# A change to a kernel

A Trainium2 kernel in raw Bass. Each change is traced through the code before it is run; then its result is given, and at the end why.

## The inputs

From the reference program:

~~~python
kernel_name = 'mk_perceiver_d1_seqx_r8_dd0bd0'
~~~

The reference program's inputs, by name, type and shape:

~~~text
x: float32 [32, 64, 128]
ctx_512: float32 [32, 1601, 64]
L0_xattn_ln1_g: float32 [128]
L0_xattn_ln1_b: float32 [128]
L0_xattn_ln2_g: float32 [128]
L0_xattn_ln2_b: float32 [128]
L0_xattn_a1_wq: float32 [16, 128, 32]
L0_xattn_a1_wk: float32 [16, 128, 32]
L0_xattn_a1_wv: float32 [16, 128, 32]
L0_xattn_a1_li1_w: float32 [512, 128]
L0_xattn_a1_li1_b: float32 [128]
L0_xattn_a1_lnx_g: float32 [128]
L0_xattn_a1_lnx_b: float32 [128]
L0_xattn_a1_lny_g: float32 [128]
L0_xattn_a1_lny_b: float32 [128]
L0_xattn_a1_ln3_g: float32 [128]
L0_xattn_a1_ln3_b: float32 [128]
L0_xattn_a1_li2_w: float32 [128, 512]
L0_xattn_a1_li2_b: float32 [512]
L0_xattn_a1_li3_w: float32 [512, 128]
L0_xattn_a1_li3_b: float32 [128]
L0_xattn_a2_wq: float32 [16, 128, 32]
L0_xattn_a2_wk: float32 [16, 64, 32]
L0_xattn_a2_wv: float32 [16, 64, 32]
L0_xattn_a2_li1_w: float32 [512, 128]
L0_xattn_a2_li1_b: float32 [128]
L0_xattn_a2_lnx_g: float32 [128]
L0_xattn_a2_lnx_b: float32 [128]
L0_xattn_a2_lny_g: float32 [64]
L0_xattn_a2_lny_b: float32 [64]
L0_xattn_a2_ln3_g: float32 [128]
L0_xattn_a2_ln3_b: float32 [128]
L0_xattn_a2_li2_w: float32 [128, 512]
L0_xattn_a2_li2_b: float32 [512]
L0_xattn_a2_li3_w: float32 [512, 128]
L0_xattn_a2_li3_b: float32 [128]
L0_attn_Wq: float32 [128, 128]
L0_attn_bq: float32 [128]
L0_attn_Wk1: float32 [128, 128]
L0_attn_bk1: float32 [128]
L0_attn_Wv: float32 [128, 128]
L0_attn_bv: float32 [128]
L0_attn_Wk2: float32 [128, 128]
L0_attn_bk2: float32 [128]
L0_attn_Wp: float32 [128, 128]
L0_attn_bp: float32 [128]
L0_ffn_shared_w1: float32 [256, 128]
L0_ffn_shared_w2: float32 [128, 256]
L0_ffn_expert_w1: float32 [8, 256, 128]
L0_ffn_expert_w2: float32 [8, 128, 256]
L0_ffn_router_w: float32 [8, 128]
L0_ffn_ln_gamma: float32 [128]
L0_ffn_ln_beta: float32 [128]
~~~

## The kernel

This version passes the check below. Parts that the changes do not touch are left out, as marked.

~~~python
from contextlib import ExitStack
import concourse.bass as bass
from concourse import mybir
F32 = mybir.dt.float32
F16 = mybir.dt.float16
ALU = mybir.AluOpType
ACT = mybir.ActivationFunctionType
AX = mybir.AxisListType
P = 128
B, S, C = 32, 64, 128
T, CY = 1601, 64
H, D = 16, 32
TOK = B * S
GROUPS = 4
GB = B // GROUPS
GT = GB * S // P
GN = GB * S
FF = 4 * C
FT = FF // P
# ... lines 20 to 28 left out
HB = 4
HS = H * S
class Chain:
    def __init__(self, eng, sem, base):
        self.eng, self.sem, self.base, self.n = eng, sem, base, 0
    def __call__(self, ins):
        self.n += 1
        ins.then_inc(self.sem, 1)
        self.eng.wait_ge(self.sem, self.base + self.n)
def spread(ap, shape):
    return ap.unsqueeze(len(ap.shape)).broadcast_to(shape)
def perceiver_kernel(nc, a, out):
    with ExitStack() as whole:
        def sb(name, shape, dt=F32, scope=whole):
            return scope.enter_context(nc.sbuf_tensor(name, shape, dt))
        ps = whole.enter_context(nc.psum_tensor("banks", [P, 8, 512], F32))
# ... lines 45 to 55 left out
        rows = ["xattn_ln1_g", "xattn_ln1_b", "xattn_ln2_g", "xattn_ln2_b", "xattn_a1_li1_b", "xattn_a1_li3_b",
# ... lines 57 to 62 left out
        w["query_fold"] = sb("query_fold", [P, H, 2, CY])
        w["value_fold"] = sb("value_fold", [P, H // 2, C])
# ... lines 65 to 67 left out
        w["before"] = sb("before", [P, P])
# ... lines 69 to 71 left out
        w["later"] = sb("later", [P, S])
# ... lines 73 to 75 left out
        w["s2"] = sb("s2", [P, NX])
        w["router"] = sb("router", [P, NE])
        w["iota_down"] = sb("iota_down", [P, NE])
# ... lines 79 to 86 stand in the diff
                latent_self_attention(nc, a, w, ps, lambda n, s, d=F32: sb("self_" + n, s, d, inner))
        w["attended"] = sb("attended", [P, B, 512])
        with ExitStack() as inner:
            cross_attention(nc, a, w, ps, lambda n, s, d=F32: sb("cross_" + n, s, d, inner))
        with ExitStack() as inner:
            finish_tokens(nc, a, out, w, ps, lambda n, s, d=F32: sb("fin_" + n, s, d, inner))
# ... lines 93 to 106 stand in the diff
        low2 = sb("low2", [P, NX, FE])
        half1 = sb("half1", [P, 2 * NX])
        half2 = sb("half2", [P, NX])
# ... lines 110 to 118 left out
        attn_in, ffn_in, vec_in, rest_in = sem("attn_in"), sem("ffn_in"), sem("vec_in"), sem("rest_in")
# ... lines 120 to 122 left out
        filled, by_act, by_dve = sem("filled"), sem("by_act"), sem("by_dve")
        attn_n = [0]
        ffn_n = [0]
        vec_n = [0]
# ... lines 127 to 141 stand in the diff
                sp.dma_start(x[:, :, :], a["x"].rearrange("(i b) s c -> (b s) i c", b=2)).then_inc(x_in, 16)
                for n in ("L0_xattn_ln1_g", "L0_xattn_ln1_b"):
                    sp.dma_start(w["row"][:, w["row_of"][n], :], a[n].partition_broadcast(P)).then_inc(ln1_in, 16)
# ... lines 145 to 153 stand in the diff
                sp.dma_start(w2[:, 1:, :], a["L0_ffn_expert_w2"].rearrange("e d f -> d e f")).then_inc(ffn_in, 16)
                sp.dma_start(router_rows[:, :], a["L0_ffn_router_w"]).then_inc(ffn_in, 16)
                ffn_n[0] = 80
                for n in ("a1", "a2"):
                    sp.dma_start(w["li2"][n][:, :], a[f"L0_xattn_{n}_li2_w"]).then_inc(rest_in, 16)
                    sp.dma_start(w["li3"][n][:, :, :], a[f"L0_xattn_{n}_li3_w"].rearrange("(k p) c -> p k c", p=P)).then_inc(rest_in, 16)
                    rest_n[0] += 32
                for k, n in enumerate(("Wq", "Wk1", "Wv", "Wk2")):
                    sp.dma_start(w["qkvz"][:, k, :], a["L0_attn_" + n]).then_inc(rest_in, 16)
                    rest_n[0] += 16
                sp.dma_start(w["wp"][:, :], a["L0_attn_Wp"]).then_inc(rest_in, 16)
                rest_n[0] += 16
                for n in ("a1", "a2"):
                    for f in range(FT):
                        src = a[f"L0_xattn_{n}_li2_b"][P * f:P * f + P]
                        sp.dma_start(w["li2_b"][n][:, f:f + 1], src.unsqueeze(1)).then_inc(rest_in, 16)
                        rest_n[0] += 16
                for n, i in w["row_of"].items():
                    if n in ("L0_xattn_ln1_g", "L0_xattn_ln1_b"):
                        continue
                    sp.dma_start(w["row"][:, i, :], a[n].partition_broadcast(P)).then_inc(rest_in, 16)
                    rest_n[0] += 16
                for k, n in enumerate(("bq", "bk1", "bv", "bk2")):
                    sp.dma_start(w["qkvz_b"][:, k, :], a["L0_attn_" + n].partition_broadcast(P)).then_inc(rest_in, 16)
                    rest_n[0] += 16
                sp.wait_ge(rest_in, rest_n[0])
            @block.scalar
            def _(act):
                for n, i in w["vec_of"].items():
                    src = a[n]
# ... lines 184 to 200 stand in the diff
                    elif kind == "value_fold":
                        dst = w["value_fold"][:, :, :].rearrange("p (q r) c -> p q r c", r=4)[:, :, k, :]
                        last = act.copy(dst, bank[:, 0:2 * C].rearrange("p (k c) -> p k c", k=2))
                    elif kind == "turn_x":
                        last = act.copy(w["xqT"][:, 4 * P * k:4 * P * k + 4 * P], bank)
                    elif kind == "router":
                        last = act.copy(w["router"][:, :], bank[:, 0:NE])
# ... lines 208 to 210 left out
                    last.then_inc(by_act, 1)
            @block.gpsimd
            def _(pool):
# ... lines 214 to 239 left out
                step(pool.memset(w["later"][:, :], 1.0))
                for p0 in (0, S):
# ... lines 242 to 247 stand in the diff
            def _(dve):
                step = Chain(dve, dve_steps, 0)
                dve.wait_ge(x_in, 16)
                step(norms.on_vector(dve, step, 0, 0, n0, x))
                dve.wait_ge(attn_in, attn_n[0])
# ... lines 253 to 257 left out
                def ternary(wide_w, low, scale, half, neg, n, width, done, scaled_too=False):
                    step(nc.vector.tensor_reduce(half[:, :], wide_w[:, :, :], AX.X, ALU.add, apply_absolute_value=True))
                    step(nc.vector.tensor_scalar(scale[:, :], half[:, :], 1.0 / width, MAGIC_MIN_SCALE, ALU.mult, ALU.max))
                    step(nc.vector.tensor_scalar(half[:, :], scale[:, :], 0.5, None, ALU.mult))
                    step(nc.vector.tensor_scalar(neg[:, :], scale[:, :], -0.5, None, ALU.mult))
                    step(nc.vector.tensor_tensor(low[:, :, :], wide_w[:, :, :], spread(neg[:, :], [P, n, width]), ALU.is_lt))
                    step(nc.vector.tensor_tensor(wide_w[:, :, :], wide_w[:, :, :], spread(half[:, :], [P, n, width]), ALU.is_gt))
                    last = nc.vector.tensor_tensor(wide_w[:, :, :], wide_w[:, :, :], low[:, :, :], ALU.subtract)
                    if scaled_too:
                        step(last)
# ... lines 268 to 274 stand in the diff
                    if kind == "turn_narrow":
                        raw = turned_raw[k]
                        step(nc.vector.tensor_copy(raw[:, :, :], bank[:, 0:4 * CY].rearrange("p (k c) -> p k c", k=4)))
                        for q in range(4):
                            for u in range(2 if k == "a2_wk" else 1):
                                dst = key_turned[:, q, u, :] if k == "a2_wk" else value_turned[:, q, :]
# ... lines 281 to 287 stand in the diff
                dve.wait_ge(ln1_in, 32)
                step(nc.vector.tensor_tensor(n0[:, :, :], n0[:, :, :], wide_row(w, "L0_xattn_ln1_g", NT), ALU.mult))
# ... lines 290 to 295 left out
            @block.tensor
            def _(pe):
                pe.wait_ge(attn_in, attn_n[0])
                pe.wait_ge(pool_steps, 2)
                ident = w["ident"]
                for n, (kind, k) in enumerate(items):
                    if n >= 4:
                        wait_taken(pe, n - 4)
                    bank = ps[:, n % 4, :]
                    four = bank.rearrange("p (k c) -> p k c", k=4)
# ... lines 306 to 321 left out
                    elif kind == "router":
                        pe.wait_ge(ffn_in, ffn_n[0])
                        last = nc.tensor.transpose(bank[:, 0:NE], router_rows[:, :], ident[0:NE, 0:NE])
                    elif kind == "turn_x":
                        pe.wait_ge(x_normed, 1)
                        for q in range(4):
                            last = nc.tensor.transpose(four[:, q, :], n0[:, 4 * k + q, :], ident[:, :])
                    elif kind in ("t1", "t2"):
                        pe.wait_ge(tern1 if kind == "t1" else tern2, 1)
                        src = w1[:, :, :] if kind == "t1" else w2[:, :, :].rearrange("p e (k f) -> p (e k) f", k=2)
# ... lines 332 to 350 stand in the diff
    def __init__(self, nc, sb, var_ready, rstd_ready, per, tag, tiles=GT):
        self.nc, self.per, self.var_ready, self.rstd_ready, self.tiles = nc, per, var_ready, rstd_ready, tiles
# ... lines 353 to 356 left out
    def moments(self, dve, step, src):
# ... lines 358 to 380 left out
def latent_self_attention(nc, a, w, ps, sb):
    with ExitStack() as ctx:
        sem = lambda n: ctx.enter_context(nc.semaphore("s_" + n))
        n0 = sb("n0", [P, GT, C])
        xo = sb("xo", [P, GT, C])
        x3 = sb("x3_group", [P, GT, C])
# ... lines 387 to 394 stand in the diff
        prob = sb("prob", [P, 2, H, S])
        probT = sb("probT", [P, 2, H // 2, P])
        hid = sb("hid", [P, FT, GN])
        dve_steps = sem("dve_steps")
        var_ready, rstd_ready = sem("var_ready"), sem("rstd_ready")
        xy_ready = sem("xy_ready")
# ... lines 401 to 406 stand in the diff
        NORMS = 3
# ... lines 408 to 442 stand in the diff
                with pool.Fori(0, GROUPS) as g:
                    for p in range(pairs):
                        pool.wait_ge(normed, g * pairs + (p + 1))
                        pool.tensor_tensor(prob[:, p % 2, :, :], prob[:, p % 2, :, :],
                                           w["later"][:, :].unsqueeze(1).broadcast_to([P, H, S]), ALU.mult).then_inc(masked, 1)
                    for k in range(NORMS):
                        norms.on_pool(pool, g, k, w["minus_half"])
            @block.vector
            def _(dve):
                tt = nc.vector.tensor_tensor
                four = lambda b: ps[:, b, :].rearrange("p (i c) -> p i c", i=GT)
                def attention(g, step):
                    step(tt(xo[:, :, :], w["x3"][:, bass.ds(g * GT, GT), :], wide_row(w, "L0_xattn_a1_li1_b"), ALU.add))
                    def shift(p):
                        dve.wait_ge(scored, g * pairs + (p + 1))
                        sc = ps[:, 2 * (p % 2):2 * (p % 2) + 2, :].rearrange("p k (h t) -> p (k h) t", t=S)
                        step(nc.vector.tensor_reduce(mx[:, p % 2, :], sc, AX.X, ALU.max))
                        if p >= 2:
                            dve.wait_ge(probs_turned, g * pairs + (p - 1))
                        tt(prob[:, p % 2, :, :], sc, spread(mx[:, p % 2, :], [P, H, S]), ALU.subtract).then_inc(shifted, 1)
                    def normalise(p):
                        dve.wait_ge(exped, g * pairs + (p + 1))
                        step(nc.vector.tensor_reduce(den[:, p % 2, :], prob[:, p % 2, :, :], AX.X, ALU.add))
                        step(nc.vector.reciprocal(rden[:, p % 2, :], den[:, p % 2, :]))
                        tt(prob[:, p % 2, :, :], prob[:, p % 2, :, :], spread(rden[:, p % 2, :], [P, H, S]), ALU.mult).then_inc(normed, 1)
# ... lines 468 to 477 stand in the diff
                            take(arg[0], x)
                        elif kind == "moments3":
                            dve.wait_ge(attended_pair, g * pairs + pairs)
                            step(tt(xo[:, :, :], xo[:, :, :], four(SUMS), ALU.add))
                            norms.moments(dve, step, xo)
                        elif kind == "apply3":
# ... lines 484 to 506 left out
                walk(FIRST, 0)
                with dve.Fori(0, GROUPS - 1) as g:
                    one_pass(g, SCHEDULE)
                one_pass(GROUPS - 1, LAST)
            @block.scalar
            def _(act):
                act.sem_inc(q_taken, 1)
                def features(x):
                    src = w["xqT"][:, bass.ds(x * GN, GN)]
# ... lines 516 to 525 stand in the diff
                            take(arg[0], x)
                        elif kind == "turn3":
                            act.wait_ge(n3_turned, g + 1)
                            act.activation(h3T[:, :], ps[:, TURN, :], ACT.Identity, scale=vec("a1_ln3_g"), bias=vec("a1_ln3_b")).then_inc(h3_ready, 1)
                        elif kind == "hid":
                            f = arg[0]
                            act.wait_ge(hid_filled, g * FT + (f + 1))
                            act.activation(hid[:, f, :], ps[:, HID + f % 2, :], ACT.Gelu, bias=w["li2_b"]["a1"][:, f:f + 1]).then_inc(hid_ready, 1)
                        elif kind == "turnq":
                            act.wait_ge(q_turned, g + 1)
                            act.activation(w["xqT"][:, bass.ds(g * GN, GN)], ps[:, TURN, :], ACT.Identity, scale=vec("a2_lnx_g"),
                                           bias=vec("a2_lnx_b")).then_inc(q_taken, 1)
# ... lines 538 to 554 stand in the diff
                features(0)
                walk(FIRST, 0)
                with act.Fori(0, GROUPS - 1) as g:
                    attention(g, False)
                    walk(SCHEDULE, g + 1, g)
                attention(GROUPS - 1, True)
                walk(LAST, GROUPS, GROUPS - 1)
                act.wait_ge(q_taken, GROUPS + 1)
            @block.tensor
            def _(pe):
                ident = w["ident"]
                def turn(src, done):
                    for i in range(GT):
                        last = nc.tensor.transpose(ps[:, TURN, P * i:P * i + P], src[:, i, :], ident[:, :])
                    last.then_inc(done, 1)
                def make(n, x, g=None):
                    if n == 0:
# ... lines 572 to 594 stand in the diff
                        if kind == "item":
                            make(arg[0], x, g)
                        elif kind == "turn3":
                            pe.wait_ge(n3_ready, g + 1)
                            pe.wait_ge(q_taken, g + 1)
                            turn(n0, n3_turned)
                        elif kind == "hid":
# ... lines 602 to 604 left out
                            if f >= 2:
                                pe.wait_ge(hid_ready, g * FT + (f - 1))
                            nc.tensor.matmul(ps[:, HID + f % 2, :], w["li2"]["a1"][:, P * f:P * f + P], h3T[:, :], start=True, stop=True).then_inc(hid_filled, 1)
                        elif kind == "mlp":
                            pe.wait_ge(hid_ready, g * FT + FT)
                            for i in range(GT):
                                for f in range(FT):
                                    last = nc.tensor.matmul(ps[:, SUMS, C * i:C * i + C], hid[:, f, P * i:P * i + P], w["li3"]["a1"][:, f, :],
                                                            start=(f == 0), stop=(f == FT - 1))
                            last.then_inc(mlp_done, 1)
                        elif kind == "turnq":
# ... lines 616 to 631 stand in the diff
                        pe.wait_ge(masked, g * pairs + (p + 1))
                        if p >= 1:
                            pe.wait_ge(probT_ready, g * pairs + p)
                        flat = prob[:, p % 2, :, :].rearrange("p (k j) t -> p k (j t)", j=2)
                        for k in range(H // 2):
# ... lines 637 to 655 stand in the diff
                    walk(SCHEDULE, g + 1, g)
                attention(GROUPS - 1)
                walk(LAST, GROUPS, GROUPS - 1)
def cross_attention(nc, a, w, ps, sb):
    RING, SCORE, SUM = 4, 0, 7
    with ExitStack() as ctx:
        sem = lambda n: ctx.enter_context(nc.semaphore("c_" + n))
# ... lines 663 to 686 left out
        scored, exp_done, summed, sum_out = sem("scored"), sem("exp_done"), sem("summed"), sem("sum_out")
# ... lines 688 to 694 left out
        rows = [("rows",)]
# ... lines 696 to 715 left out
        ITEMS = sum(len(s) for i in range(HB) for s in schedule(i, False))
        QUERIES, FIRST = 4 * (HB // 2), len(first)
        PASSES = B // HB
        class Ring:
            def __init__(self, base):
                self.base, self.n = base, 0
            def take(self):
                n = self.n
                self.n += 1
                return n
        def slot_of(x):
            return x % HB
        with nc.Block() as block:
            @block.sync
            def _(sp):
                def load(x, slot):
                    sp.wait_ge(raw_free, x + 1)
                    src = a["ctx_512"][bass.ds(x, 1), :, :].rearrange("o t c -> (o t) c")
                    sp.dma_start(raw[:, slot % 2, 0:TJ - 1, :], src[0:P * (TJ - 1), :].rearrange("(p j) c -> p j c", j=TJ - 1)).then_inc(raw_in[slot % 2], 16)
                    sp.dma_start(raw[0:TLAST, slot % 2, TJ - 1, :], src[P * (TJ - 1):T, :]).then_inc(raw_in[slot % 2], 16)
                def place_max(x, slot):
                    sp.wait_ge(rows_ready, x + 1)
                    sp.dma_start(q_hi[0:1, slot, :], max_rows[:, :]).then_inc(rows_in, 16)
# ... lines 739 to 751 left out
            def _(pool):
# ... lines 753 to 758 left out
                def normalise(x, slot):
# ... lines 760 to 779 left out
                def one_pass(g, last):
                    for i in range(HB if not last else HB - 2):
                        pool.wait_ge(summed, (g * HB + i) * TJ + 2)
# ... lines 783 to 788 left out
            def _(dve):
                copy = nc.vector.tensor_copy
# ... lines 791 to 800 left out
                def take(ring, item, x, slot):
                    n = ring.take()
                    bank = ps[:, RING + n % 3, :]
                    kind = item[0]
                    dve.wait_ge(ring_filled, ring.base + (n + 1))
                    if kind == "turn":
                        m = (P * 8, P * (TJ - 8))[item[1]]
                        last = copy(ctx_T[:, slot, P * 8 * item[1]:P * 8 * item[1] + m], bank.bitcast(F16)[:, 0:m])
                    elif kind == "query":
                        dve.wait_ge(hi_done, ring.queries + 1)
                        ring.queries += 1
                        k = item[1]
                        v = lambda t: t[:, slot:slot + 2, :].rearrange("p b (h s) -> p h b s", h=H)[:, 4 * k:4 * k + 4, :, :]
                        last = nc.vector.tensor_tensor(v(q_lo), bank.rearrange("p (h b s) -> p h b s", h=4, b=2), v(q_hi), ALU.subtract)
                    elif kind == "score":
                        last = nc.vector.tensor_reduce(part_max[:, item[1], item[2]:item[2] + 1], bank, AX.X, ALU.max)
                    elif kind == "rest":
                        q = item[1]
                        last = nc.vector.tensor_reduce(part_max[:, 4 * q:4 * q + 4, FULL], bank[:, 0:4 * REST].rearrange("p (k t) -> p k t", k=4),
                                                       AX.X, ALU.max)
                    else:
                        last = copy(max_rows[:, :], ps[0:H // 2, RING + n % 3, 0:P])
                    last.then_inc(ring_done, 1)
                    if kind == "rows":
                        dve.wait_ge(ring_done, ring.base + (n + 1))
                        dve.sem_inc(rows_ready, 1)
# ... lines 827 to 866 left out
            def _(act):
                act.sem_inc(exp_done, 2)
                act.sem_inc(sum_out, 1)
                def high(n, base, k, slot):
                    act.wait_ge(ring_filled, base + (n + 1))
                    v = q_hi[:, slot:slot + 2, :].rearrange("p b (h s) -> p h b s", h=H)[:, 4 * k:4 * k + 4, :, :]
                    act.copy(v, ps[:, RING + n % 3, :].rearrange("p (h b s) -> p h b s", h=4, b=2)).then_inc(hi_done, 1)
                def sums_out(x):
                    act.wait_ge(summed, x * TJ + (TJ + 2))
                    act.copy(w["attended"][:, bass.ds(x, 1), :].rearrange("p o n -> p (o n)"), ps[:, SUM, :]).then_inc(sum_out, 1)
# ... lines 877 to 879 left out
                def one_pass(g, last):
                    ring = Ring(g * ITEMS + FIRST)
                    for i in range(HB):
                        x = g * HB + i
                        for j, items in enumerate(schedule(i, last)):
                            t = x * TJ + j
                            act.wait_ge(scored, t + 1)
                            act.wait_ge(summed, t + 1)
# ... lines 888 to 901 left out
            def _(pe):
                pe.sem_inc(summed, 2)
                pe.sem_inc(parts_turned, 1)
                def put(ring, item, x, slot):
                    n = ring.take()
                    bank = ps[:, RING + n % 3, :]
# ... lines 908 to 919 left out
                            last = nc.tensor.matmul(bank[:, P * h:P * h + P], w["query_fold"][:, 4 * k + h, :, :].rearrange("p u c -> p (u c)"),
                                                    w["xqT"][:, bass.ds(x * S, 2 * S)], start=True, stop=True)
# ... lines 922 to 953 left out
                def tile_sum(x, i, j):
# ... lines 955 to 964 left out
                    last.then_inc(summed, 1)
# ... lines 966 to 983 left out
def finish_tokens(nc, a, out, w, ps, sb):
    with ExitStack() as ctx:
        sem = lambda n: ctx.enter_context(nc.semaphore("f_" + n))
        den = sb("den", [P, 2, B * 512 // P])
        both = sb("both", [P, P])
        out_bias = sb("out_bias", [P, 1, C])
        att = sb("att", [P, GB, H // 2, S])
# ... lines 991 to 996 left out
        hid = sb("hid", [P, FT, GN])
# ... lines 998 to 1004 left out
        pairs = spare[:, 0:4, :].rearrange("p (u k) (d c) -> p u (k d) c", u=2, c=C)
# ... lines 1006 to 1021 left out
        norm_ready, turned, nT_ready = sem("norm_ready"), sem("turned"), sem("nT_ready")
# ... lines 1023 to 1034 left out
        RING, SUMS, TURN = 4, 6, 7
# ... lines 1036 to 1050 left out
        before = [s for s in BODY if s[0] not in ("up", "down")]
        experts = [s for s in BODY if s[0] in ("up", "down")]
        with nc.Block() as block:
            @block.sync
            def _(sp):
                rows = [w["attended"][CY * half:CY * half + 1, :, :].rearrange("p b n -> p (b n)") for half in range(2)]
                for half in range(2):
                    sp.dma_start(den[:, half, :], rows[half]).then_inc(den_in, 16)
                sp.dma_start(x0[:, :, :], xv[:, 0:GT, :]).then_inc(x0_in, 16)
                sp.wait_ge(den_inv, 1)
                for half in range(2):
                    sp.dma_start(rows[half], den[:, half, :]).then_inc(inv_in, 16)
                def store(y):
                    sp.wait_ge(acc_done, y * NX + (NX + 2))
                    sp.dma_start(ov[:, bass.ds(y * GT, GT), :], acc[:, :, :]).then_inc(out_stored, 16)
                with sp.Fori(0, GROUPS - 1) as y:
                    sp.wait_ge(added_ready, y + 1)
# ... lines 1068 to 1106 left out
            def _(dve):
# ... lines 1108 to 1117 left out
                def walk(schedule, x, y=None):
                    step = Chain(dve, dve_steps, x * STEPS)
                    for kind, *arg in schedule:
# ... lines 1121 to 1162 left out
                        elif kind == "sum":
                            half = arg[1]
# ... lines 1165 to 1170 left out
                            if half == 1:
                                dve.wait_ge(sums_read, x * 4 * GT + (2 * n + 2))
                                dst = o1[:, n, :] if n < GT else o2[:, n - GT, :]
# ... lines 1174 to 1244 left out
            def _(pe):
# ... lines 1246 to 1248 left out
                    last = nc.tensor.matmul(ps[:, SUMS, 0:C], both[:, :], w["value_fold"][:, k, :], start=(k == 0), stop=(k == H // 2 - 1))
# ... lines 1250 to 1252 left out
                def walk(schedule, x, y=None):
                    for kind, *arg in schedule:
# ... lines 1255 to 1264 left out
                                    last = nc.tensor.matmul(ps[S * u:S * u + S, SUMS, C * n:C * n + C], att[:, 2 * n + u, k, :], w["value_fold"][:, k, :],
                                                            start=(k == 0), stop=(k == H // 2 - 1))
# ... lines 1267 to 1297 left out
                        elif kind == "sum":
                            half = arg[1]
# ... lines 1300 to 1347 left out
~~~

## The check

Each version is built for the chip and then run in the instruction-level simulator with its race detector on. The run must end, and the outputs must be finite and agree with the reference within bounds. A version can fail by a data race, a semaphore race, a deadlock, NaN or inf, wrong values, a read of memory that it has not written, or a refusal by the build. The simulator fills memory that was never written with NaN and refuses most reads of bytes that still belong to an earlier tile.

## Change 1, to the kernel above

~~~diff
--- before.py
+++ after.py
@@ -79,8 +79,10 @@
         w["x3"] = sb("x3", [P, TOK // P, C])
         w["xqT"] = sb("xqT", [P, TOK])
         with ExitStack() as scope:
-            w["key_fold"] = sb("key_fold", [P, H, C], F32, scope)
-            w["value_fold1"] = sb("value_fold1", [P, 2, H // 2, C], F32, scope)
+            w["a1"] = {n: sb(f"a1_{n}", [P, H, D], F32, scope) for n in ("wq", "wk", "wv")}
+            w["a1"]["li1"] = sb("a1_li1", [P, 4, C], F32, scope)
+            w["keys"] = sb("keys", [P, H // 4, GB, 4, S], F32, scope)
+            w["values"] = sb("values", [P, GB, H // 2, 2, D], F32, scope)
             with ExitStack() as inner:
                 prepare_weights(nc, a, w, ps, lambda n, s, d=F32: sb("prep_" + n, s, d, inner))
             with ExitStack() as inner:
@@ -93,14 +95,14 @@
 def prepare_weights(nc, a, w, ps, sb):
     with ExitStack() as ctx:
         sem = lambda n: ctx.enter_context(nc.semaphore("p_" + n))
-        wide = {n: sb(f"w_{n}", [P, H, D]) for n in ("a1_wq", "a1_wk", "a1_wv", "a2_wq")}
+        wide = {"a2_wq": sb("w_a2_wq", [P, H, D])}
         narrow = {n: sb(f"w_{n}", [CY, H, D]) for n in ("a2_wk", "a2_wv")}
         narrow_g = {n: sb(f"wg_{n}", [CY, H, D]) for n in ("a2_wk", "a2_wv")}
         turned = {n: sb(f"t_{n}", [P, 4, P]) for n in wide}
         turned_raw = {n: sb(f"tr_{n}", [P, 4, CY]) for n in narrow}
         key_turned = sb("key_turned", [P, 4, 2, CY])
         value_turned = sb("value_turned", [P, 4, CY])
-        li1 = {n: sb(f"li1_{n}", [P, 4, C]) for n in ("a1", "a2")}
+        li1 = sb("li1", [P, 4, C])
         w1 = sb("w1", [P, 2 * NX, C])
         w2 = sb("w2", [P, NX, FE])
         low1 = sb("low1", [P, 2 * NX, C])
@@ -127,15 +129,15 @@
         rest_n = [0]
         items = [("turn_wide", n) for n in wide] + [("turn_narrow", n) for n in narrow]
         items += [("value_bias", None)]
-        items += [(k, r) for r in range(4) for k in ("key_fold", "value_fold1", "query_fold", "value_fold")]
+        items += [(k, r) for r in range(4) for k in ("query_fold", "value_fold")]
         items += [("turn_x", q) for q in range(NT // 4)] + [("router", None)]
         items += [("t1", q) for q in range(5)] + [("t2", q) for q in range(5)]
-        NARROW = 3
-        assert [n for n, (kind, k) in enumerate(items) if kind in ("turn_narrow", "value_bias")] == [4, 5, 6]
+        by_vector = [kind in ("turn_narrow", "value_bias") for kind, k in items]
         def wait_taken(eng, n):
-            if n >= 4:
-                eng.wait_ge(by_dve, min(n - 3, NARROW))
-            eng.wait_ge(by_act, n + 1 if n < 4 else max(4, n + 1 - NARROW))
+            of_dve = sum(by_vector[:n + 1])
+            if of_dve:
+                eng.wait_ge(by_dve, of_dve)
+            eng.wait_ge(by_act, n + 1 - of_dve)
         with nc.Block() as block:
             @block.sync
             def _(sp):
@@ -145,9 +147,12 @@
                 for n, t in list(wide.items()) + list(narrow.items()):
                     sp.dma_start(t[:, :, :], a["L0_xattn_" + n].rearrange("h c d -> c h d")).then_inc(attn_in, 16)
                     attn_n[0] += 16
-                for n, t in li1.items():
-                    sp.dma_start(t[:, :, :], a[f"L0_xattn_{n}_li1_w"].rearrange("(k p) c -> p k c", p=P)).then_inc(attn_in, 16)
-                    attn_n[0] += 16
+                sp.dma_start(li1[:, :, :], a["L0_xattn_a2_li1_w"].rearrange("(k p) c -> p k c", p=P)).then_inc(attn_in, 16)
+                attn_n[0] += 16
+                for n in ("wq", "wk", "wv"):
+                    sp.dma_start(w["a1"][n][:, :, :], a["L0_xattn_a1_" + n].rearrange("h c d -> c h d")).then_inc(rest_in, 16)
+                sp.dma_start(w["a1"]["li1"][:, :, :], a["L0_xattn_a1_li1_w"].rearrange("(k p) c -> p k c", p=P)).then_inc(rest_in, 16)
+                rest_n[0] += 64
                 sp.dma_start(w1[:, 0:2, :], a["L0_ffn_shared_w1"].rearrange("(k p) d -> p k d", p=P)).then_inc(ffn_in, 16)
                 sp.dma_start(w1[:, 2:, :], a["L0_ffn_expert_w1"].rearrange("e (k p) d -> p (e k) d", p=P)).then_inc(ffn_in, 16)
                 sp.dma_start(w2[:, 0, :], a["L0_ffn_shared_w2"]).then_inc(ffn_in, 16)
@@ -184,17 +189,13 @@
                     act.dma_start(w["vec"][0:src.shape[0], i:i + 1], src.unsqueeze(1)).then_inc(vec_in, 16)
                     vec_n[0] += 16
                 for n, (kind, k) in enumerate(items):
-                    if n in (4, 5, 6):
+                    if by_vector[n]:
                         continue
                     act.wait_ge(filled, n + 1)
                     bank = ps[:, n % 4, :]
                     four = bank.rearrange("p (k c) -> p k c", k=4)
                     if kind == "turn_wide":
                         last = act.copy(turned[k][:, :, :], four)
-                    elif kind == "key_fold":
-                        last = act.copy(w["key_fold"][:, :, :].rearrange("p (q r) c -> p q r c", r=4)[:, :, k, :], four)
-                    elif kind == "value_fold1":
-                        last = act.copy(w["value_fold1"][:, k % 2, k // 2::2, :], four)
                     elif kind == "query_fold":
                         dst = w["query_fold"][:, :, :, :].rearrange("p (q r) u c -> p q r (u c)", r=4)[:, :, k, :]
                         last = act.copy(dst, four)
@@ -242,6 +243,8 @@
                     v = w["later"][p0:p0 + S, :]
                     step(pool.affine_select(out=v, in_=v, compare_op=ALU.is_ge, fill=0.0, base=-1,
                                             pattern=[[1, S]], channel_multiplier=-1))
+                step(pool.memset(w["keys"][:, :, :, :, :], 0.0))
+                step(pool.memset(w["values"][:, :, :, :, :], 0.0))
                 for e in range(NE):
                     step(pool.memset(w["iota_down"][:, e:e + 1], float(NE - e)))
             @block.vector
@@ -268,7 +271,7 @@
                         last = nc.vector.tensor_tensor(wide_w[:, :, :], wide_w[:, :, :], spread(scale[:, :], [P, n, width]), ALU.mult)
                     last.then_inc(done, 1)
                 for n, (kind, k) in enumerate(items):
-                    if n not in (4, 5, 6):
+                    if not by_vector[n]:
                         continue
                     dve.wait_ge(filled, n + 1)
                     bank = ps[:, n % 4, :]
@@ -281,7 +284,7 @@
                                 last = nc.vector.tensor_scalar(dst, raw[:, q, :], raw[:, q, 0:1],
                                                                QUERY_SCALE if k == "a2_wk" else 1.0, ALU.subtract, ALU.mult)
                     else:
-                        dve.wait_ge(by_dve, n - 4)
+                        dve.wait_ge(by_dve, 2)
                         last = nc.vector.tensor_copy(value_turned[:, :, 0], bank[:, 0:4])
                     last.then_inc(by_dve, 1)
                 step(norms.on_vector(dve, step, 0, 1, n0, n0))
@@ -332,19 +335,15 @@
                         for q in range(min(4, 2 * NX - 4 * k)):
                             last = nc.tensor.transpose(four[:, q, :], src[:, 4 * k + q, :], ident[:, :])
                     else:
-                        wait_taken(pe, 6)
+                        wait_taken(pe, 3)
                         for q in range(4):
                             rows = slice(r0, r0 + D)
-                            if kind == "key_fold":
-                                o, l, r = four[:, q, :], turned["a1_wk"][rows, q, :], turned["a1_wq"][rows, q, :]
-                            elif kind == "value_fold1":
-                                o, l, r = four[:, q, :], turned["a1_wv"][rows, q, :], li1["a1"][rows, q, :]
-                            elif kind == "query_fold":
+                            if kind == "query_fold":
                                 o, l = four[:, q, :], turned["a2_wq"][rows, q, :]
                                 r = key_turned[rows, q, :, :].rearrange("p u c -> p (u c)")
                             else:
                                 o = ps[CY * (q // 2):CY * (q // 2) + CY, n % 4, C * (q % 2):C * (q % 2) + C]
-                                l, r = value_turned[rows, q, :], li1["a2"][rows, q, :]
+                                l, r = value_turned[rows, q, :], li1[rows, q, :]
                             last = nc.tensor.matmul(o, l, r, start=True, stop=True)
                     last.then_inc(filled, 1)
 class Norms:
@@ -387,8 +386,9 @@
         xnT = sb("xnT", [P, GN])
         ynT = sb("ynT", [P, GN])
         h3T = sb("h3T", [P, GN])
-        keys = sb("keys", [P, GB, H, S])
-        values = sb("values", [P, GB, H // 2, C])
+        keys, values = w["keys"], w["values"]
+        queries = sb("queries", [P, H // 4, GN])
+        att = sb("att", [P, 2, H // 4, P])
         mx = sb("mx", [P, 2, H])
         den = sb("den", [P, 2, H])
         rden = sb("rden", [P, 2, H])
@@ -401,6 +401,7 @@
         items_filled, items_by_act, items_by_dve = sem("items_filled"), sem("items_by_act"), sem("items_by_dve")
         scored, shifted, exped, normed, masked = (sem("scored"), sem("shifted"), sem("exped"), sem("normed"), sem("masked"))
         probs_turned, probT_ready, attended_pair = sem("probs_turned"), sem("probT_ready"), sem("attended_pair")
+        summed, att_ready = sem("summed"), sem("att_ready")
         n3_ready, n3_turned, h3_ready = sem("n3_ready"), sem("n3_turned"), sem("h3_ready")
         hid_filled, hid_ready, mlp_done = sem("hid_filled"), sem("hid_ready"), sem("mlp_done")
         x3_ready, q_normed, q_turned, q_taken = sem("x3_ready"), sem("q_normed"), sem("q_turned"), sem("q_taken")
@@ -408,35 +409,31 @@
         norms = Norms(nc, sb, var_ready, rstd_ready, NORMS, "s")
         STEPS = 23
         pairs = GT
-        KEYS = H
-        ITEMS = KEYS + 2 * GB
+        QUERY, KEY, VALUE, ITEMS = 0, 4, 8, 12
         TURN, SUMS = 7, 6
         HID = 4
         vec = lambda n: w["vec"][:, w["vec_of"]["L0_xattn_" + n]:w["vec_of"]["L0_xattn_" + n] + 1]
         item = lambda *ns: [("item", n) for n in range(*ns)]
-        SCHEDULE = [("moments3",)] + item(0, 6) + [("apply3",)] + item(6, 7) + [("turn3",)] + item(7, 8) + [("hid", f) for f in range(FT)] + [("mlp",)]
-        SCHEDULE += [("moments4",)] + item(8, 12) + [("apply4",), ("moments5",)] + item(12, 15) + [("apply5",), ("turnq",)] + item(15, KEYS)
+        SCHEDULE = [("moments3",)] + item(0, 4) + [("apply3",)] + item(4, 6) + [("turn3",)] + item(6, 7) + [("hid", f) for f in range(FT)]
+        SCHEDULE += item(7, 8) + [("mlp",), ("moments4",)] + item(8, 10) + [("apply4",), ("moments5",)] + item(10, 12) + [("apply5",), ("turnq",)]
         LAST = [s for s in SCHEDULE if s[0] != "item"]
-        FIRST = item(0, KEYS)
-        stage = lambda kind, p: [(kind, p)]
-        ON_PE = stage("scores", 0) + stage("scores", 1) + item(16, 24) + stage("probs", 0) + stage("scores", 2) + item(24, 28)
-        ON_PE += stage("probs", 1) + stage("scores", 3) + item(28, ITEMS) + stage("sums", 0) + stage("sums", 1) + stage("probs", 2)
-        ON_PE += stage("probs", 3) + stage("sums", 2) + stage("sums", 3)
-        ON_DVE = stage("shift", 0) + stage("shift", 1) + stage("normalise", 0) + stage("normalise", 1)
-        ON_DVE += stage("shift", 2) + stage("normalise", 2) + stage("shift", 3) + stage("normalise", 3)
-        ON_ACT = stage("exp", 0) + item(16, 18) + stage("exp", 1) + item(18, 24) + stage("out", 0) + item(24, 26) + stage("exp", 2)
-        ON_ACT += item(26, 28) + stage("out", 1) + item(28, 30) + stage("exp", 3) + item(30, ITEMS) + stage("features", 0) + stage("out", 2) + stage("out", 3)
-        BY_DVE = KEYS // 2
-        BY_ACT = ITEMS - BY_DVE
-        assert GT == 4 and ITEMS == 32
-        def item_bank(n):
-            return n % 4 if n < KEYS else 6 + n % 2
-        def item_out(n):
-            bank = ps[:, item_bank(n), :]
-            if n < KEYS:
-                return keys[:, :, n, :], bank.rearrange("p (b t) -> p b t", b=GB)
-            m = n - KEYS
-            return values[:, m // 2, 4 * (m % 2):4 * (m % 2) + 4, :], bank.rearrange("p (h c) -> p h c", h=4)
+        FIRST = item(0, ITEMS)
+        order = lambda text: [(stage.rstrip("0123"), int(stage[-1])) for stage in text.split()]
+        ON_PE = order("scores0 scores1 probs0 scores2 probs1 scores3 sums0 probs2 sums1 out0 probs3 sums2 out1 sums3 out2 out3")
+        ON_DVE = order("shift0 shift1 normalise0 normalise1 shift2 normalise2 shift3 normalise3")
+        ON_ACT = order("exp0 exp1 probs0 exp2 probs1 exp3 features0 att0 probs2 att1 probs3 att2 att3")
+        assert GT == 4
+        def item_parts(n):
+            bank = n % 4
+            if n < KEY:
+                return [[(queries[:, n, h * (GN // 2):h * (GN // 2) + GN // 2], ps[:, bank, h * (GN // 2):h * (GN // 2) + GN // 2])] for h in range(2)]
+            if n < VALUE:
+                block = lambda r: (keys[D * r:D * r + D, n - KEY, :, r, :], ps[D * r:D * r + D, bank, :].rearrange("p (b t) -> p b t", b=GB))
+                return [[block(0), block(1)], [block(2), block(3)]]
+            rows = lambda j: slice(S * j, S * j + S)
+            m = 2 * (n - VALUE)
+            return [[(values[rows(j), m + u, :, j, :], ps[rows(j), bank, 256 * u:256 * u + 256].rearrange("p (k d) -> p k d", d=D)) for u in range(2)]
+                    for j in range(2)]
         with nc.Block() as block:
             @block.gpsimd
             def _(pool):
@@ -468,10 +465,10 @@
                     for kind, n in ON_DVE:
                         (shift if kind == "shift" else normalise)(n)
                 def take(n, x):
-                    if n < KEYS and n % 2 == 1:
-                        dve.wait_ge(items_filled, x * ITEMS + (n + 1))
-                        dst, src = item_out(n)
-                        nc.vector.tensor_copy(dst, src).then_inc(items_by_dve, 1)
+                    dve.wait_ge(items_filled, x * ITEMS + (n + 1))
+                    for dst, src in item_parts(n)[1]:
+                        last = nc.vector.tensor_copy(dst, src)
+                    last.then_inc(items_by_dve, 1)
                 def walk(schedule, x, g=None, step=None):
                     for kind, *arg in schedule:
                         if kind == "item":
@@ -516,10 +513,10 @@
                     act.activation(xnT[:, :], src, ACT.Identity, scale=vec("a1_lnx_g"), bias=vec("a1_lnx_b")).then_inc(xy_ready, 1)
                     act.activation(ynT[:, :], src, ACT.Identity, scale=vec("a1_lny_g"), bias=vec("a1_lny_b")).then_inc(xy_ready, 1)
                 def take(n, x):
-                    if n >= KEYS or n % 2 == 0:
-                        act.wait_ge(items_filled, x * ITEMS + (n + 1))
-                        dst, src = item_out(n)
-                        act.copy(dst, src).then_inc(items_by_act, 1)
+                    act.wait_ge(items_filled, x * ITEMS + (n + 1))
+                    for dst, src in item_parts(n)[0]:
+                        last = act.copy(dst, src)
+                    last.then_inc(items_by_act, 1)
                 def walk(schedule, x, g=None):
                     for kind, *arg in schedule:
                         if kind == "item":
@@ -538,17 +535,20 @@
                 def turn_out(g, p):
                     act.wait_ge(probs_turned, g * pairs + (p + 1))
                     if p >= 2:
-                        act.wait_ge(attended_pair, g * pairs + (p - 1))
+                        act.wait_ge(summed, g * pairs + (p - 1))
                     act.copy(probT[:, p % 2, :, :], ps[:, HID:HID + 2, :].rearrange("p k (h s) -> p (k h) s", s=P)).then_inc(probT_ready, 1)
                 def attention(g, last):
                     for kind, n in ON_ACT:
-                        if kind == "item":
-                            take(n, g)
-                        elif kind == "exp":
+                        if kind == "exp":
                             act.wait_ge(shifted, g * pairs + (n + 1))
                             act.activation(prob[:, n % 2, :, :], prob[:, n % 2, :, :], ACT.Exp, scale=SCORE_SCALE).then_inc(exped, 1)
-                        elif kind == "out":
+                        elif kind == "probs":
                             turn_out(g, n)
+                        elif kind == "att":
+                            act.wait_ge(summed, g * pairs + (n + 1))
+                            if n >= 2:
+                                act.wait_ge(attended_pair, g * pairs + (n - 1))
+                            act.copy(att[:, n % 2, :, :], ps[:, TURN, :].rearrange("p (k s) -> p k s", s=P)).then_inc(att_ready, 1)
                         elif not last:
                             act.wait_ge(items_filled, g * ITEMS + ITEMS)
                             features(g + 1)
@@ -572,23 +572,18 @@
                         pe.wait_ge(xy_ready, x * 2 + 2)
                         if g is not None:
                             pe.wait_ge(shifted, g * pairs + pairs)
-                    if 4 <= n < KEYS:
-                        if n % 2 == 0:
-                            pe.wait_ge(items_by_act, x * BY_ACT + (n // 2 - 1))
-                        else:
-                            pe.wait_ge(items_by_dve, x * BY_DVE + (n // 2 - 1))
-                    if n == KEYS:
-                        pe.wait_ge(q_taken, x + 1)
-                    if n >= KEYS + 2:
-                        pe.wait_ge(items_by_act, x * BY_ACT + (BY_DVE + n - KEYS - 1))
-                    if n < KEYS:
-                        last = nc.tensor.matmul(ps[:, item_bank(n), :], w["key_fold"][:, n, :], ynT[:, :], start=True, stop=True)
+                    if n >= 4:
+                        pe.wait_ge(items_by_act, x * ITEMS + (n - 3))
+                        pe.wait_ge(items_by_dve, x * ITEMS + (n - 3))
+                    if n < VALUE:
+                        weights = w["a1"]["wq" if n < KEY else "wk"][:, 4 * (n % 4):4 * (n % 4) + 4, :].rearrange("p h d -> p (h d)")
+                        last = nc.tensor.matmul(ps[:, n % 4, :], weights, (xnT if n < KEY else ynT)[:, :], start=True, stop=True)
                     else:
-                        b, half = (n - KEYS) // 2, n % 2
-                        for par in range(2):
-                            last = nc.tensor.matmul(ps[S * par:S * par + S, item_bank(n), :], ynT[:, S * b:S * b + S],
-                                                    w["value_fold1"][:, par, 4 * half:4 * half + 4, :].rearrange("p h c -> p (h c)"),
-                                                    start=True, stop=True)
+                        for u in range(2):
+                            b = 2 * (n - VALUE) + u
+                            for j in range(2):
+                                last = nc.tensor.matmul(ps[S * j:S * j + S, n % 4, 256 * u:256 * u + 256], ynT[:, S * b:S * b + S],
+                                                        w["a1"]["wv"][:, j::2, :], start=True, stop=True)
                     last.then_inc(items_filled, 1)
                 def walk(schedule, x, g=None):
                     for kind, *arg in schedule:
@@ -616,16 +611,16 @@
                             pe.wait_ge(q_normed, g + 1)
                             turn(n0, q_turned)
                 def attention(g):
-                    pe.wait_ge(items_by_act, g * BY_ACT + (KEYS - BY_DVE))
-                    pe.wait_ge(items_by_dve, g * BY_DVE + BY_DVE)
+                    pe.wait_ge(items_by_act, g * ITEMS + ITEMS)
+                    pe.wait_ge(items_by_dve, g * ITEMS + ITEMS)
                     def scores(p):
                         if p >= 2:
                             pe.wait_ge(shifted, g * pairs + (p - 1))
-                        for half in range(2):
+                        for q in range(H // 4):
                             for u in range(2):
                                 b = 2 * p + u
-                                last = nc.tensor.matmul(ps[S * u:S * u + S, 2 * (p % 2) + half, :], xnT[:, S * b:S * b + S],
-                                                        keys[:, b, 8 * half:8 * half + 8, :].rearrange("p h t -> p (h t)"),
+                                last = nc.tensor.matmul(ps[S * u:S * u + S, 2 * (p % 2) + q // 2, 256 * (q % 2):256 * (q % 2) + 256],
+                                                        queries[:, q, S * b:S * b + S], keys[:, q, b, :, :].rearrange("p h t -> p (h t)"),
                                                         start=True, stop=True)
                         last.then_inc(scored, 1)
                     def turn_probs(p):
@@ -637,19 +632,25 @@
                             last = nc.tensor.transpose(ps[:, HID + k // 4, P * (k % 4):P * (k % 4) + P], flat[:, k, :], ident[:, :])
                         last.then_inc(probs_turned, 1)
                     def sums(p):
+                        pe.wait_ge(probT_ready, g * pairs + (p + 1))
                         if p == 0:
-                            pe.wait_ge(items_by_act, g * BY_ACT + BY_ACT)
-                        pe.wait_ge(probT_ready, g * pairs + (p + 1))
+                            pe.wait_ge(q_taken, g + 1)
+                        else:
+                            pe.wait_ge(att_ready, g * pairs + p)
                         for k in range(H // 2):
                             for u in range(2):
-                                last = nc.tensor.matmul(ps[S * u:S * u + S, SUMS, C * p:C * p + C], probT[:, p % 2, k, S * u:S * u + S],
-                                                        values[:, 2 * p + u, k, :], start=(k == 0), stop=(k == H // 2 - 1))
+                                last = nc.tensor.matmul(ps[S * (k % 2):S * (k % 2) + S, TURN, P * (k // 2) + S * u:P * (k // 2) + S * u + S],
+                                                        values[:, 2 * p + u, k, :, :].rearrange("p j d -> p (j d)"),
+                                                        probT[:, p % 2, k, S * u:S * u + S], start=True, stop=True)
+                        last.then_inc(summed, 1)
+                    def project(p):
+                        pe.wait_ge(att_ready, g * pairs + (p + 1))
+                        for q in range(H // 4):
+                            last = nc.tensor.matmul(ps[:, SUMS, C * p:C * p + C], att[:, p % 2, q, :], w["a1"]["li1"][:, q, :],
+                                                    start=(q == 0), stop=(q == H // 4 - 1))
                         last.then_inc(attended_pair, 1)
                     for kind, n in ON_PE:
-                        if kind == "item":
-                            make(n, g)
-                        else:
-                            dict(scores=scores, probs=turn_probs, sums=sums)[kind](n)
+                        dict(scores=scores, probs=turn_probs, sums=sums, out=project)[kind](n)
                 walk(FIRST, 0)
                 with pe.Fori(0, GROUPS - 1) as g:
                     attention(g)
~~~

### Trace

1. The hunks in order:
   - Scope: `key_fold` and `value_fold1` go; `a1` weights, `keys` and `values` come.
   - Prepare buffers: `wide` keeps only `a2_wq`, and `li1` becomes one tensor.
   - Items: two fold kinds go, and `wait_taken` counts `by_vector`.
   - Loads: four a1 DMAs on `rest_in`.
   - ACT/DVE: item indices now go by `by_vector`. Pool: two memsets. PE: folds wait on item 3.
   - Self-attention: `queries`, `att`, semaphores `summed` and `att_ready`, 12 items in banks 0–3, new orders, split `take`.
   - PE: new `make`, `scores`, `sums` and `project`, with TURN (7) and SUMS (6) for outputs.

2. Prepare counts. Items are n=0 wide, 1 and 2 narrow, 3 bias, 4–11 folds. `wait_taken(pe, 3)` asks `by_dve` 3 and `by_act` 1, exactly items 0–3. Fold 5 waits on item 1: `by_dve` 1, `by_act` 1. Fold 8 waits on item 4: 3 and 2. The bias copy waits `by_dve` 2, the two narrow items. The counts agree. The PE's bias branch is left out.

3. Loads. `attn_n` rises by 48 + 16. The four a1 loads add 64 to `rest_n`, and `sp.wait_ge(rest_in, rest_n[0])` runs after all of them, so the weights land before the block ends. Pool zeroes `keys` and `values` through `step`. The off-diagonal blocks therefore have a writer.

4. Space. The scope gains 8 + 32 + 16 − 16 = 40 KiB. Prepare gives back 14 KiB; self-attention gives back 64 and takes 12. The full total cannot be formed from the printed lines. The later phases hold a 64 KiB `attended` that prepare does not.

5. Arithmetic. A key item gives rows 32r+d for heads 4q+r, copied to `keys[32r.., q, :, r, :]`, so the stationary `queries[:, q, ...]` against 256 key columns yields four separate heads. Scores land at bank q//2, columns 256·(q%2)+64r, which matches the `(k h) t` view. Values hold head 2k+j in row half j. `sums` puts (j d) at partitions 64·(k%2), columns 128·(k//2)+64u. `att` row 32·(h%4)+d then meets `li1` row 128q+p. The values agree.

6. Are accumulation bits disturbed? `project` runs four matmuls per pair in SUMS, start at q=0. Each group ends before the next pair's start clears the bank's bits, and scores and sums do not accumulate. Closed by `start=(q == 0)` and the sequential loop.

7. Does the new order deadlock?
   - PE `sums0` needs `probT_ready` 1 and `q_taken` 1 (the initial `sem_inc`).
   - ACT `att0` needs `summed` 1. PE `sums1` needs `att_ready` 1, `probT_ready` 2.
   - ACT `probs2` needs `probs_turned` 3, issued by PE before `sums1`, and `summed` 1.
   - PE `sums2` needs `att_ready` 2; ACT `att2` needs `attended_pair` 1, from `out0` before it.
   - PE `sums3` needs `att_ready` 3 and `probT_ready` 4; ACT `att3` needs `attended_pair` 2, from `out1` before `sums3`.

   No cycle appears. In the walks, PE, ACT and DVE take items 0–11 in the same order; item 6 follows turn3 and item 7 follows the hids on both PE and ACT.

8. Reuse across passes. Items 0–3 of the next pass overwrite banks 0–3 after `shifted` g·4+4. `queries`, `keys` and `values` are rewritten only after `items_filled`, which PE raises after its last scores and sums; the Trainium skill states that matmuls complete in program order. TURN goes from `att3` to turn3 through `att_ready` 4, waited on by `out3`. SUMS is rewritten in pass g+1 only after `q_taken`, which follows DVE's reads through `q_normed`. Closed.

9. Who reads an item's bank? ACT's `take` waits `items_filled, x*ITEMS + (n+1)` and copies `item_parts(n)[0]`. DVE's `take` waits for the same value and copies `item_parts(n)[1]`. Nothing orders the two copies of one item.
   - Keys n=4: ACT reads partitions 0–31 and 32–63, DVE 64–95 and 96–127. Quadrants are separate.
   - Values n=8: ACT reads partitions 0–63, DVE 64–127. Separate again.
   - Queries n=0: the part is `ps[:, bank, h*(GN//2):h*(GN//2)+GN//2]`. ACT reads bank 0, all partitions, columns 0–255; DVE reads bank 0, all partitions, columns 256–511.

   Is a pair of reads at disjoint columns harmless? The Trainium skill's PSUM page says no: ScalarE read with VectorE read on one bank × quadrant raises a collision, disjoint columns included, and the readers may get wrong data.

10. Does a wait separate the query copies? In the first walk, PE fills bank 0 and raises `items_filled` to 1. ACT has finished `features(0)`, since item 0 waits `xy_ready` 2, and is waiting for 1. DVE is in `walk(FIRST, 0)`, also waiting for 1. Both are released by that increment. Items 1–3 repeat this in banks 1–3. The next PE write waits for both engines, which does not order the engines against each other. The removed `take` gave each whole bank to one engine by parity, so this overlap is new.

11. Remaining operand question: the value matmul's moving operand `wv[:, j::2, :]` is 8 runs of 32, 256 elements, against 256 output columns. The element counts match; whether the builder wants equal ranks is not shown.

12. Weighing: counts, semaphore order and values close. The fault met first is in the first item of self-attention, where ACT and DVE read all four quadrants of bank 0 with no ordering. The forecast is a PSUM bank conflict reported as a data race; the remaining doubt is whether the checker counts read against read.

Verdict before the run: it fails with a data race (chance of passing: 36 in 100).

### Result

The version failed with a data race.

~~~text
PsumBankConflict: PSUM bank conflict (core 0): Activation READ(banks) and the earlier DVE READ(banks) both use PSUM bank 0, partitions 0-31, and nothing orders them: the earlier instruction is DVE instruction #182 and engine Activation is only synchronized with DVE instructions through #181.
Prior Instruction I-705 : DVE TensorCopy wait:S[s_items_filled]>=1 out=[dt.float32@self_queries_set+256:[[2048, 128], [1, 256]]] in=[dt.float32@banks_set+256:[[4096, 128], [1, 256]]]  update:S[s_items_by_dve]++1
Current Instruction I-1101 : ACT TensorCopy wait:S[s_items_filled]>=1 out=[dt.float32@self_queries_set:[[2048, 128], [1, 256]]] in=[dt.float32@banks_set:[[4096, 128], [1, 256]]]  update:S[s_items_by_act]++1
~~~

## Trying a fix

Step 9 found it: query item 0 gives ACT I-1101 columns 0-255 and DVE I-705 columns 256-511 of bank 0, across all 128 partitions. Both wait only for `s_items_filled` 1. A split by partition halves, as the value items use, separates the quadrants of all four query items.

~~~diff
--- before.py
+++ after.py
@@ -427,5 +427,5 @@
             bank = n % 4
             if n < KEY:
-                return [[(queries[:, n, h * (GN // 2):h * (GN // 2) + GN // 2], ps[:, bank, h * (GN // 2):h * (GN // 2) + GN // 2])] for h in range(2)]
+                return [[(queries[S * h:S * h + S, n, :], ps[S * h:S * h + S, bank, :])] for h in range(2)]
             if n < VALUE:
                 block = lambda r: (keys[D * r:D * r + D, n - KEY, :, r, :], ps[D * r:D * r + D, bank, :].rearrange("p (b t) -> p b t", b=GB))
~~~

ACT now reads partitions 0-63 and DVE 64-127 of each query bank, so no quadrant is shared. The halves cover all 128 by 512 values, with one copy per engine, so counts and space stay. Key and value items already split by quadrant. The new TURN and SUMS handoffs have run no further than the fault; recounted, their waits hold. The main doubt is a later race or a wrong value that this stop hid. Chance of passing: 85 in 100.

The patched version passed the check.

The pass confirms that the partition split removes the reported bank conflict and that nothing later in the check fails; the patched version was not run on a chip. It cures the fault and adds no wait: ACT and DVE may still copy one query bank at the same time, in different quadrants. It gives up only the column split. Key and value items needed no such edit. The recount of the SUMS handoff rests in part on DVE code in lines 484 to 506, which are left out; that part is borne out only by the pass.

## Why change 1 failed

The rule comes from the Trainium skill's PSUM page: two engines may not access one PSUM bank in the same 32-partition quadrant unordered, even when both read and the columns are disjoint. Before the change, each item's whole bank went to one engine, so no two engines copied out of one item's bank.

The fault can do harm on a chip where the two copies overlap: that page measured such reads as raising `PSUM_COLLISION`, mostly with wrong data for the readers. This kernel was not run on one.

The trace in hindsight. The forecast before the run was right. Step 9 decided it by setting the column split against the quadrant rule, and step 10 found no wait between the two copies.

Step 5 is inexact in "Scores land at bank q//2": the code has `2 * (p % 2) + q // 2`, so odd pairs use banks 2 and 3. Step 10's "by parity" held only for `n < KEYS`; items from `KEYS` on all went to ACT.

The first result settles step 12's doubt: the checker does count a read against a read. The patched version leaves `w["a1"]["wv"][:, j::2, :]` alone and passes, so step 11's doubt closes, and step 4's unformed space total fits. Step 2 left the PE's bias branch unread.

To carry over. When a change lets ScalarE and VectorE both access one PSUM bank, check that their partition ranges share no 32-partition quadrant or that a wait orders the two accesses, since disjoint columns do not separate them, even when both only read.
